# A change to a kernel

A Trainium2 kernel in raw Bass. Each change is traced through the code before it is run; then its result is given, and at the end why.

## The inputs

The reference program's inputs, by name, type and shape:

~~~text
x: float32 [8, 768, 32, 32]
L0_conv_W_qkv: float32 [2304, 768]
L0_conv_W_proj: float32 [768, 768]
L0_conv_b_proj: float32 [768]
L1_conv_offset: float32 [48, 2]
~~~

## The kernel

This version passes the check below. Parts that the changes do not touch are left out, as marked.

~~~python
from contextlib import ExitStack
import concourse.bass as bass
from concourse import mybir
F32 = mybir.dt.float32
F16 = mybir.dt.float16
BF16 = mybir.dt.bfloat16
I32 = mybir.dt.int32
ALU = mybir.AluOpType
ACT = mybir.ActivationFunctionType
AX_X = mybir.AxisListType.X
ABSMAX = bass.bass_isa.ReduceOp.absmax
P = 128
def gn_attention_displace(nc, x, w_qkv, w_proj, b_proj, offset, out):
    B, C, H, W = x.shape
    N = H * W
    CT = C // P
    MT = N // P
    HALF = 512
    NH = 12
    HD = C // NH
    NP = NH // 2
    G = 32
    GC = C // G
    F = offset.shape[0]
    FC = C // F
    FPT = P // FC
    MARGIN = H * W + W
    ROW = N + 2 * MARGIN
    EPS = 1e-5
    KV = 2 * C
    PC = 4 * HD
    UQ = MT // 2
    NU = NP * UQ
    RING = 8
    NA_RING = 3
    H_UP = 64.0
    W_TOP = 16384.0
    V_DOWN = 2.0 ** -19
    RND = 12582912.0
    NT = NP * MT * 2
    PU = 2 * CT
    x_t = x.rearrange("b (t p) h w -> b p t (h w)", p=P)
    out_t = out.rearrange("b (t p) h w -> b p t (h w)", p=P)
    def scratch(name, shape, dt=F32):
        return nc.dram_tensor(name, shape, dt, kind="Internal").ap()
# ... lines 46 to 51 left out
    with ctx:
        def sb(name, shape, dt=F32):
            return ctx.enter_context(nc.sbuf_tensor(name, shape, dt))
        def sem(name):
            return ctx.enter_context(nc.semaphore(name))
# ... lines 57 to 88 left out
        def small(parts, *shape):
            n = 1
            for k in shape:
                n *= k
            v = bt[0:parts, cut_at[0]:cut_at[0] + n]
            cut_at[0] += n
            if len(shape) == 2:
                v = v.rearrange("p (a b) -> p a b", b=shape[1])
            return v
# ... lines 98 to 135 left out
        ps = ctx.enter_context(nc.psum_tensor("ps", [P, 8, HALF], F32))
# ... lines 137 to 139 left out
        D_BANK = 6
# ... lines 141 to 197 left out
        s_r = sem("s_r")
        s_on = sem("s_on")
        s_ohi = sem("s_ohi")
        s_olo = sem("s_olo")
        s_x1in = [sem(f"s_x1in{t}") for t in range(CT)]
        s_xb = sem("s_xb")
# ... lines 204 to 218 left out
        def hold(eng, s):
            eng.sem_inc(s, 1)
        def run(eng, first, body, last):
            first()
            with eng.Fori(0, B - 2) as b:
                body(b, True)
            body(B - 2, False)
            last(B - 1)
        MD = (7, 7, 7, 7, 5, 5)
        ADDS_TO = [0]
        for n in MD:
            ADDS_TO.append(ADDS_TO[-1] + 2 * (n - 1))
        NADD = ADDS_TO[NP]
        def add_count(p, s, m):
            return ADDS_TO[p] + 2 * (max(m, 1) - 1) + s + 1
        def acc_of(p, s):
            return acc[:, (2 * p + s) % NA_RING, :]
        def ring_of(p, s, m):
            return ring[:, ((p * MT + m) * 2 + s) % RING, :]
        def a_count(b, h):
            return b * 48 + 16 * (h // 4 + 1)
        WU = (KV // P + CT) * CT // 3
        WKU = KV // P * CT // 3
        QUARTER = KV // P * C // 4
        def w_unit(u):
            if u < WKU:
                r, k = divmod(u, CT)
                parts = [w[:, k, :].rearrange("p (q two c) -> p q two c", two=2, c=P)[:, r % 2 * 3:r % 2 * 3 + 3, r // 2, :] for w in wkv]
                bank = ps[:, u % 4, 0:3 * P].rearrange("p (q c) -> p q c", c=P)
                return parts, scale[:, 0:1], wkv_nat, k, r, bank
            r, k = divmod(u - WKU, CT)
            parts = [w[:, k, r * 3 * P:(r + 1) * 3 * P].rearrange("p (q c) -> p q c", c=P) for w in wp]
            bank = ps[:, 4 + u % 2, 0:3 * P].rearrange("p (q c) -> p q c", c=P)
            return parts, scale[:, 1:2], wp_nat, k, r, bank
        GCH = 6
        GV = {"x": 3, "y": 1}
        def stats_to_groups(sp, k, b):
            sp.wait_ge(s_stat[k], b + 1)
            sp.dma_start(cs_rows[k].rearrange("(t p) s -> p t s", p=P), mv[k][:, :, :]).then_inc(s_cs[k], 16)
            sp.wait_ge(s_cs[k], b * 16 + 16)
            sp.dma_start(gin[k][:, :, :], cs_rows[k].rearrange("(g c) s -> g c s", c=GC)).then_inc(s_gin[k], 16)
        def stats_out(sp, k, b):
            sp.wait_ge(s_gout[k], b + 1)
            sp.dma_start(gs_rows[k].rearrange("(g c) s -> g c s", c=GC), gout[k][:, :, :]).then_inc(s_gs[k], 16)
        def stats_to_channels(sp, k, b):
            sp.wait_ge(s_gs[k], b * 16 + 16)
            sp.dma_start(rb[k][:, :, :], gs_rows[k].rearrange("(t p) s -> p t s", p=P)).then_inc(s_rb[k], 16)
        def group_var(dve, k, b):
            n = [0]
            def link(ins):
                n[0] += 1
                ins.then_inc(s_gch[k], 1)
                dve.wait_ge(s_gch[k], b * GCH + n[0])
# ... lines 272 to 282 left out
        def group_spread_x(dve, b, up):
            k = "x"
            g = gs[k]
            dve.wait_ge(s_pow[k], b + 1)
            nc.vector.tensor_scalar(gout[k][:, :, 0], gd[k][:, :], 0.0, g[:, 4:5], ALU.mult, ALU.add)
            nc.vector.tensor_scalar(g[:, 5:6], g[:, 1:2], g[:, 4:5], -1.0, ALU.mult, ALU.mult).then_inc(s_gvar[k], 1)
            dve.wait_ge(s_gvar[k], b * GV[k] + 2)
            nc.vector.tensor_scalar(gout[k][:, :, 1], gd[k][:, :], 0.0, g[:, 5:6], ALU.mult, ALU.add).then_inc(s_gvar[k], 1)
            dve.wait_ge(s_gvar[k], b * GV[k] + 3)
            nc.vector.tensor_scalar(gout[k][:, :, :], gout[k][:, :, :], up, None, ALU.mult).then_inc(s_gout[k], 1)
        def group_spread_y(dve, b):
            k = "y"
            g = gs[k]
            nc.vector.tensor_scalar(gout[k][:, :, 1], gd[k][:, :], 0.0, g[:, 1:2], ALU.mult, ALU.add)
            dve.wait_ge(s_pow[k], b + 1)
            nc.vector.tensor_scalar(gout[k][:, :, 0], gd[k][:, :], 0.0, g[:, 4:5], ALU.mult, ALU.add).then_inc(s_gout[k], 1)
        def group_pow(pool, k, b):
            pool.wait_ge(s_gvar[k], b * GV[k] + 1)
            nc.gpsimd.tensor_tensor(gs[k][:, 4:5], gs[k][:, 3:4], mhalf[:, :], ALU.pow).then_inc(s_pow[k], 1)
        @block.sync
        def _(sp):
            def a_write(b, q):
                sp.wait_ge(s_at, b * NP + q + 1)
                sp.dma_start(a_rows[2 * q:2 * q + 2, :].rearrange("h (m n) -> (h m) n", n=P), at[:, :]).then_inc(s_arow, 16)
            def a_broadcast(b, q, later):
                sp.wait_ge(s_arow, (b * NP + q) * 16 + 16)
                if later or q >= 2:
                    hold(sp, s_held_sp)
                    sp.wait_ge(s_exp, b * NT + 2 * MT * (q - 1))
                for h in (2 * q, 2 * q + 1):
                    sp.dma_start(a_sb[:, h % 4, :], a_rows[h:h + 1, :].broadcast_to((P, N))).then_inc(s_a[h % 4], 16)
            def d_rows(b, p):
                sp.wait_ge(s_dsb, b * NP + p + 1)
                for g in range(4):
                    sp.dma_start(dt_sb[32 * g:32 * g + 32, :], d_sb[32 * g:32 * g + 1, :]).then_inc(s_dt, 16)
            def r_write(b, p):
                sp.wait_ge(s_rt, b * NP + p + 1)
                sp.dma_start(r_rows.rearrange("s (a n) -> (s a) n", n=2 * N // P), dt_sb[:, :]).then_inc(s_rrow, 16)
            def r_broadcast(b, p, later):
                sp.wait_ge(s_rrow, (b * NP + p) * 16 + 16)
                if later or p:
                    hold(sp, s_held_sp)
                    sp.wait_ge(s_olo, b * NP + p)
                for s in (0, 1):
                    sp.dma_start(r_t[s * HD:(s + 1) * HD, :],
                                 r_rows[s:s + 1, :].broadcast_to((HD, N))).then_inc(s_r, 16)
# ... lines 329 to 373 left out
            def y_chain(b):
                stats_to_groups(sp, "y", b)
                stats_out(sp, "y", b)
                stats_to_channels(sp, "y", b)
            def body(b, with_next):
                y_chain(b)
                span(b + 1, b, with_next)
            def last(b):
                y_chain(b)
                for t in range(CT):
                    sp.wait_ge(s_gn, b * CT + t + 1)
                    sp.dma_start(shift_rows[t][:, MARGIN:MARGIN + N], tail_g[t]).then_inc(s_gst_tail[t], 16)
                for t in range(CT):
                    sp.wait_ge(s_fin, b * CT + t + 1)
                    sp.dma_start(out_t[b, :, t, :], x1[:, t, :]).then_inc(s_out_last[t], 16)
                for t in range(CT):
                    sp.wait_ge(s_out_last[t], 16)
# ... lines 391 to 393 left out
            def windows(t, dst, s_landed):
                nc.gpsimd.indirect_dma_start(dst, None, shift_rows[t].rearrange("c r -> (c r)").unsqueeze(0),
                                             bass.IndirectOffsetOnAxis(first_i[:, t:t + 1], 1)).then_inc(s_landed, 16)
# ... lines 397 to 439 left out
            def body(b, with_next):
                group_pow(pool, "y", b)
                layer1(b)
                if with_next:
                    group_pow(pool, "x", b + 2)
            def last(b):
                group_pow(pool, "y", b)
                for t in range(CT):
                    pool.wait_ge(s_gst_tail[t], 16)
                    hold(pool, s_held_pool)
                    windows(t, tail_g[t], s_sh_tail[t])
            run(pool, first, body, last)
        @block.scalar
        def _(act):
            def h_first(b, t):
                act.wait_ge(s_hf, b * CT + t + 1)
                nc.scalar.activation(h_sp[:, t, 0, :], y_t[t], ACT.Copy).then_inc(s_hhi, 1)
            def make_h(b):
                act.wait_ge(s_rb["x"], b * 16 + 16)
                act.wait_ge(s_pv, b * (NT // 2))
                act.wait_ge(s_acc, b * NADD)
                for t in range(CT + 1):
                    if t < CT:
                        nc.scalar.activation(y_t[t], x_in[:, t, :], ACT.Identity, bias=rb["x"][:, t, 1:2],
                                             scale=rb["x"][:, t, 0:1]).then_inc(s_hf, 1)
                    if t:
                        h_first(b, t - 1)
            def load_x(b, tiles):
                for t in tiles:
                    act.dma_start(x_in[:, t, :], x_t[b, :, t, :]).then_inc(s_xin[t], 16)
            def v_evict(b, u):
                q, g = divmod(u, UQ)
                act.wait_ge(s_bn, b * NU + u + 1)
                src = ps[:, kv_bank[u % 2], :].rearrange("p (m c) -> p m c", m=2)
                nc.scalar.activation(v_sb[:, q, 2 * g:2 * g + 2, :], src[:, :, 0:P], ACT.Copy, scale=V_DOWN).then_inc(s_vev, 1)
# ... lines 475 to 489 left out
            def d_copy(b, p, later):
                act.wait_ge(s_d, b * NP + p + 1)
                if later or p:
                    act.wait_ge(s_dt, (b * NP + p) * 64)
                nc.scalar.activation(d_sb[:, :], ps[:, D_BANK, :], ACT.Copy).then_inc(s_dsb, 1)
            def add_bias(b, t):
                act.wait_ge(s_x1in[t], b * 16 + 16)
                nc.scalar.activation(x1[:, t, :], x1[:, t, :], ACT.Identity, bias=bias[:, t:t + 1]).then_inc(s_xb, 1)
            def o_first(b, p):
                act.wait_ge(s_on, b * NP + p + 1)
                nc.scalar.activation(o_sp[:, p, 0, :], r_t, ACT.Copy).then_inc(s_ohi, 1)
            def middle_tap(b, t):
                act.wait_ge(s_sh, (b * CT + t + 1) * 16)
                if t:
                    act.wait_ge(s_fin, b * CT + t)
                nc.scalar.activation(t_t, g_t, ACT.Copy, scale=taps[:, t, 1, 1:2]).then_inc(s_tap, 1)
            def phase_a(b, beside=None):
                for u in range(2 * UQ - 1):
                    v_evict(b, u)
                    if beside is not None:
                        beside(u)
# ... lines 511 to 540 left out
            def span_end(b, later):
                d_copy(b, NP - 1, later)
                add_bias(b, CT - 2)
                o_first(b, NP - 1)
                add_bias(b, CT - 1)
            def weight_first(u):
                parts, sc, t, k, r, bank = w_unit(u)
                act.wait_ge(s_wt, u + 1)
                nc.scalar.activation(parts[0], bank, ACT.Copy, scale=sc).then_inc(s_whi, 1)
            def beside_a(u):
                if u == 2:
                    act.wait_ge(s_scale, 2)
                if u >= 2:
                    weight_first(WKU + 2 * (u - 2))
                    weight_first(WKU + 2 * (u - 2) + 1)
            def beside_span(p, m):
                if (p, m) == (0, 0):
                    for w in range(2 * (2 * UQ - 1 - 2), WU - WKU):
                        weight_first(WKU + w)
                if (p, m) == (1, 0):
                    act.wait_ge(s_sub, 1)
                    nc.scalar.activation(taps[:, :, :, :], taps[:, :, :, :], ACT.Exp, scale=-2.0).then_inc(s_tapexp, 1)
# ... lines 563 to 576 left out
            def body(b, with_next):
                span_end(b, True)
                make_h(b + 1)
                phase_a(b + 1)
                span(b + 1, b, with_next)
            def last(b):
                span_end(b, True)
                for t in range(CT):
                    act.wait_ge(s_sh_tail[t], 16)
                    if t >= 2:
                        act.wait_ge(s_fin, b * CT + t - 1)
                    nc.scalar.activation(tail_t[t % 2], tail_g[t], ACT.Copy, scale=taps[:, t, 1, 1:2]).then_inc(s_tap, 1)
            run(act, first, body, last)
        @block.vector
        def _(dve):
            def channel_stats(k, t, j, src):
                nc.vector.bn_stats(bst[k][:, t, j, :], src[:, t, j * HALF:(j + 1) * HALF]).then_inc(s_bst[k], 1)
            def channel_aggregate(k, b):
                dve.wait_ge(s_bst[k], b * PU + PU)
                hold(dve, s_held_dve)
                for t in range(CT):
                    ins = nc.vector.bn_aggr(mv[k][:, t, :], bst[k][:, t, :, :].rearrange("p j s -> p (j s)"))
                ins.then_inc(s_stat[k], 1)
            def x_stats(b, tiles):
                for t in tiles:
                    dve.wait_ge(s_xin[t], b * 16 + 16)
                    for j in (0, 1):
                        channel_stats("x", t, j, x_in)
            def h_second(b, t):
                dve.wait_ge(s_hhi, b * CT + t + 1)
                nc.vector.tensor_tensor(h_sp[:, t, 1, :], y_t[t], h_sp[:, t, 0, :], ALU.subtract).then_inc(s_hlo, 1)
            def kv_stats(b, u):
                q, g = divmod(u, UQ)
                dve.wait_ge(s_kv, b * NU + u + 1)
                for m in (0, 1):
                    for c in range(4):
                        lo = m * 2 * P + c * HD
                        ins = nc.vector.bn_stats(st[:, 2 * g + m, c, :], ps[:, kv_bank[u % 2], lo:lo + HD])
                ins.then_inc(s_bn, 1)
# ... lines 616 to 628 left out
            def k_max(b, q, later):
                dve.wait_ge(s_ktp, b * NP + q + 1)
                if later or q:
                    dve.wait_ge(s_arow, (b * NP + q) * 16)
                nc.vector.tensor_reduce(kmx1[:, :], ps_kt, AX_X, ALU.max).then_inc(s_kch, 1)
                nc.vector.tensor_copy(at[:, :], ps_at).then_inc(s_at, 1)
                dve.wait_ge(s_kch, b * NP + q + 1)
                nc.vector.tensor_scalar(kdiag[:, :], ident[0:2, 0:2], kmx1[:, 0:1], None, ALU.mult).then_inc(s_kdiag, 1)
            def k_scales(b, q):
                dve.wait_ge(s_kmp, b * NP + q + 1)
                nc.vector.tensor_tensor(coef[:, 2 * q:2 * q + 2, :], m2[:, 2:4, :],
                                        ps_km.unsqueeze(2).broadcast_to((P, 2, MT)), ALU.subtract).then_inc(s_cch, 1)
                dve.wait_ge(s_cch, b * NP + q + 1)
                nc.vector.tensor_scalar(coef[:, 2 * q:2 * q + 2, :], coef[:, 2 * q:2 * q + 2, :], var_f8[:, 0:1], 0.0,
                                        ALU.mult, ALU.min).then_inc(s_coef, 1)
# ... lines 644 to 657 left out
            def d_reciprocal(b, p):
                dve.wait_ge(s_dt, (b * NP + p) * 64 + 64)
                nc.vector.reciprocal(dt_sb[:, :], dt_sb[:, :]).then_inc(s_rt, 1)
            def o_normalise(b, p):
                dve.wait_ge(s_r, (b * NP + p) * 32 + 32)
                r2 = r_t.rearrange("p (a n) -> p a n", a=2)
                k = o_bank[p % 2]
                nc.vector.tensor_tensor(r2, ps[:, k:k + 2, :], r2, ALU.mult).then_inc(s_on, 1)
            def o_second(b, p):
                dve.wait_ge(s_ohi, b * NP + p + 1)
                nc.vector.tensor_tensor(o_sp[:, p, 1, :], r_t, o_sp[:, p, 0, :], ALU.subtract).then_inc(s_olo, 1)
            def masks_y(b):
                dve.wait_ge(s_rb["y"], b * 16 + 16)
                nc.vector.tensor_tensor(mask_y[:, :, :], mask[:, :, :], rb["y"][:, :, 0:1].broadcast_to((P, CT, W)),
                                        ALU.mult).then_inc(s_msk, 1)
            def gn(b, t, dst, wait_taps=True):
                if t == 0:
                    dve.wait_ge(s_msk, b + 1)
                elif wait_taps:
                    dve.wait_ge(s_pch, b * 4 * CT + 4 * (t - 1) + 2)
                nc.vector.scalar_tensor_tensor(dst.rearrange("p (y x) -> p y x", x=W),
                                               x1[:, t, :].rearrange("p (y x) -> p y x", x=W), rb["y"][:, t, 1:2],
                                               mask_y[:, t:t + 1, :].broadcast_to((P, H, W)),
                                               ALU.subtract, ALU.mult).then_inc(s_gn, 1)
            def taps_y(b, t, src, mid):
                sh = src.rearrange("p (y x) -> p y x", x=W)
                tp = mid.rearrange("p (y x) -> p y x", x=W)
                ky = taps[:, t, 1, :]
                n = b * 4 * CT + 4 * t
                dve.wait_ge(s_tap, b * CT + t + 1)
                nc.vector.scalar_tensor_tensor(tp[:, 1:H, :], sh[:, 0:H - 1, :], ky[:, 0:1], tp[:, 1:H, :],
                                               ALU.mult, ALU.add).then_inc(s_pch, 1)
                dve.wait_ge(s_pch, n + 1)
                nc.vector.scalar_tensor_tensor(tp[:, 0:H - 1, :], sh[:, 1:H, :], ky[:, 2:3], tp[:, 0:H - 1, :],
                                               ALU.mult, ALU.add).then_inc(s_pch, 1)
# ... lines 693 to 787 left out
                    if u:
                        dve.wait_ge(s_x1, b * PU + u)
                        channel_stats("y", (u - 1) // 2, (u - 1) % 2, x1)
                dve.wait_ge(s_x1, b * PU + PU)
                channel_stats("y", CT - 1, 1, x1)
                channel_aggregate("y", b)
            def first():
                n = [0]
                def link(ins):
                    n[0] += 1
                    ins.then_inc(s_set, 1)
                    dve.wait_ge(s_set, n[0])
                def weights_max(q, dst, src):
                    dve.wait_ge(s_wabs, q + 1)
                    nc.vector.tensor_reduce(dst, src, AX_X, ALU.max).then_inc(s_wmax, 1)
                def weight_second(u):
                    parts, sc, t, kt, r, bank = w_unit(u)
                    dve.wait_ge(s_whi, u + 1)
                    nc.vector.scalar_tensor_tensor(parts[1], bank, sc, parts[0], ALU.mult, ALU.subtract).then_inc(s_wlo, 1)
                def weights_scale(k):
                    dve.wait_ge(s_wall, k + 1)
                    link(nc.vector.tensor_reduce(inv[:, k:k + 1], wmax_all[k], AX_X, ALU.max))
                    link(nc.vector.tensor_scalar(inv[:, k:k + 1], inv[:, k:k + 1], 1e-30, 1.0 / W_TOP, ALU.max, ALU.mult))
                    nc.vector.reciprocal(scale[:, k:k + 1], inv[:, k:k + 1]).then_inc(s_scale, 1)
                    dve.wait_ge(s_scale, k + 1)
                for q in range(4):
                    weights_max(q, wmax[0][:, q:q + 1], wkv_abs[:, q * QUARTER:(q + 1) * QUARTER])
                x_stats(0, range(1))
                weights_scale(0)
                link(nc.vector.tensor_scalar(var_f[:, :], inv[:, 0:1], inv[:, 0:1], 1.0 / ((HD - 1) * H_UP * H_UP), ALU.mult, ALU.mult))
                link(nc.vector.tensor_scalar(var_f8[:, :], var_f[:, :], float(HD) ** -0.5, None, ALU.mult))
                x_stats(0, range(1, CT))
                channel_aggregate("x", 0)
                for u in range(WKU // 2):
                    weight_second(u)
                group_var(dve, "x", 0)
                group_spread_x(dve, 0, H_UP)
                for u in range(WKU // 2, WKU):
                    weight_second(u)
                for t in range(CT):
                    h_second(0, t)
                weights_max(4, wmax[1], wp_abs)
                def displacements():
                    dve.wait_ge(s_small_in, 16 * (1 + CT * FPT))
                    dve.wait_ge(s_const, 4)
                    link(nc.vector.tensor_scalar(offc, offc, 64.0, 4096.0, ALU.mult, ALU.min))
                    link(nc.vector.tensor_scalar(offc, offc, -4096.0, None, ALU.max))
                    link(nc.vector.tensor_scalar(offi, offc, RND, None, ALU.add))
                    link(nc.vector.tensor_scalar(offi, offi, RND, None, ALU.subtract))
                    link(nc.vector.tensor_tensor(offc, offc, offi, ALU.subtract))
                    for j in range(3):
                        link(nc.vector.tensor_scalar(taps[:, :, :, j], offc, float(j - 1), None, ALU.add))
                    nc.vector.tensor_tensor(taps[:, :, :, :], taps[:, :, :, :], taps[:, :, :, :], ALU.mult).then_inc(s_sub, 1)
                def normalise_taps():
                    dve.wait_ge(s_tapexp, 1)
                    for t in range(CT):
                        link(nc.vector.tensor_reduce(tsum[:, t, :], taps[:, t, :, :], AX_X, ALU.add))
                    link(nc.vector.reciprocal(tsum, tsum))
                    for j in range(3):
                        link(nc.vector.tensor_tensor(taps[:, :, :, j], taps[:, :, :, j], tsum, ALU.mult))
                def masks():
                    for t in range(CT):
                        link(nc.vector.tensor_scalar(mask[:, t, :], cols, offi[:, t, 0:1], 0.0, ALU.add, ALU.is_ge))
                        link(nc.vector.tensor_scalar(mask2[:, t, :], cols, offi[:, t, 0:1], float(W - 1), ALU.add, ALU.is_le))
                    link(nc.vector.tensor_tensor(mask[:, :, :], mask[:, :, :], mask2, ALU.mult))
                def window_starts():
                    link(nc.vector.tensor_scalar(offw, offi, float(-W), float(W), ALU.max, ALU.min))
                    link(nc.vector.tensor_scalar(rows, rows, float(ROW), None, ALU.mult))
                    link(nc.vector.scalar_tensor_tensor(first_f, offw[:, :, 1], float(-W), rows, ALU.mult, ALU.add))
                    link(nc.vector.scalar_tensor_tensor(first_f, first_f, float(MARGIN), offw[:, :, 0], ALU.add, ALU.subtract))
                    nc.vector.tensor_copy(first_i[:, :], first_f).then_inc(s_starts, 1)
                def beside_a(u):
                    if u == 1:
                        weights_scale(1)
                        link(nc.vector.tensor_scalar(proj_f[:, :], inv[:, 0:1], inv[:, 1:2], 1.0 / (H_UP * V_DOWN), ALU.mult, ALU.mult))
                    if u >= 2:
                        weight_second(WKU + 2 * (u - 2))
                        weight_second(WKU + 2 * (u - 2) + 1)
                def beside_span(p, m):
                    if (p, m) == (0, 0):
                        for w in range(2 * (2 * UQ - 1 - 2), WU - WKU):
                            weight_second(WKU + w)
                    for at_, stage in (((0, 3), displacements), ((0, 7), window_starts), ((1, 3), normalise_taps), ((1, 7), masks)):
                        if (p, m) == at_:
                            stage()
                phase_a(0, None, beside_a)
                span(0, None, True, beside_span)
                dve.wait_ge(s_starts, 1)
            def body(b, with_next):
                group_end(b, True)
                phase_a(b + 1, b)
                span(b + 1, b, with_next)
            def last(b):
                group_end(b, False)
                group_var(dve, "y", b)
                group_spread_y(dve, b)
                masks_y(b)
                for t in range(CT):
                    gn(b, t, tail_g[t], False)
                for t in range(CT):
                    taps_y(b, t, tail_g[t], tail_t[t % 2])
                    taps_x(b, t, tail_t[t % 2])
            run(dve, first, body, last)
        @block.tensor
        def _(pe):
            def kv_unit(b, u, later):
                q, g = divmod(u, UQ)
                if u >= 2:
                    pe.wait_ge(s_bn, b * NU + u - 1)
                    pe.wait_ge(s_vev, b * NU + u - 1)
                elif later:
                    pe.wait_ge(s_x1, b * PU - 5 + u)
                else:
                    pe.wait_ge(s_wlo, WKU)
                for half in (0, 1):
                    m = 2 * g + half
                    for k in range(CT):
                        if u == 0 and half == 0:
                            pe.wait_ge(s_hlo, b * CT + k + 1)
                        for n, (hp, wpart) in enumerate(((0, 0), (0, 1), (1, 0))):
                            last = nc.tensor.matmul(ps[:, kv_bank[u % 2], half * 2 * P:(half + 1) * 2 * P],
                                                    h_sp[:, k, hp, m * P:(m + 1) * P],
                                                    wkv[wpart][:, k, q * 2 * P:(q + 1) * 2 * P],
                                                    start=(k == 0 and n == 0), stop=(k == CT - 1 and n == 2))
                last.then_inc(s_kv, 1)
            def k_transpose(b, q):
                pe.wait_ge(s_kmx, b * NP + q + 1)
                nc.tensor.transpose(ps_at, av[:, :, :].rearrange("p s m -> p (s m)"), ident[:, :])
                nc.tensor.transpose(ps_kt, kmx[:, :], ident[:, :]).then_inc(s_ktp, 1)
            def k_spread(b, q):
                pe.wait_ge(s_kdiag, b * NP + q + 1)
                nc.tensor.matmul(ps_km, ones[0:2, :], kdiag[:, :], start=True, stop=True).then_inc(s_kmp, 1)
            def denominators(tiles, start, stop):
                for j in (0, 1):
                    for s in (0, 1):
                        g = 2 * s + j
                        last = nc.tensor.matmul(ps[32 * g:32 * g + 32, D_BANK, :], ones[:, 0:32],
                                                tiles[s][:, j * HALF:(j + 1) * HALF], start=start, stop=stop)
                return last
            def weigh(b, p, m, later):
                if m == 0:
                    if p == 0 and later:
                        pe.wait_ge(s_x1, b * PU)
                    if p == 1 and later:
                        pe.wait_ge(s_on, b * NP)
                    if p == 1 and not later:
                        pe.wait_ge(s_wlo, WU)
                    if p >= 2:
                        pe.wait_ge(s_on, b * NP + p - 1)
                pe.wait_ge(s_exp, b * NT + (p * MT + m) * 2 + 2)
                for j in (0, 1):
                    for s in (0, 1):
                        last = nc.tensor.matmul(
                            ps[s * HD:(s + 1) * HD, o_bank[p % 2] + j, :],
                            v_sb[:, p, m, s * HD:(s + 1) * HD],
                            ring_of(p, s, m)[:, j * HALF:(j + 1) * HALF],
                            start=(m == 0), stop=(m == MT - 1))
                if m >= MD[p]:
                    if m == MD[p] and (later or p):
                        pe.wait_ge(s_dsb, b * NP + p)
                    last = denominators([ring_of(p, s, m) for s in (0, 1)], m == MD[p], False)
                last.then_inc(s_pv, 1)
            def project(b, u, ks):
                t, j = divmod(u, 2)
                for k in ks:
                    for n, (wpart, op) in enumerate(((0, 0), (1, 0), (0, 1))):
                        last = nc.tensor.matmul(ps[:, pj_bank[u % 6], :], wp[wpart][:, k, t * P:(t + 1) * P],
                                                o_sp[:, k, op, j * HALF:(j + 1) * HALF],
                                                start=(k == 0 and n == 0), stop=(k == CT - 1 and n == 2))
                if k == CT - 1:
                    last.then_inc(s_pj, 1)
            def phase_a(b, later, beside=None):
                for u in range(2 * UQ):
                    kv_unit(b, u, later)
                    if beside is not None:
                        beside(u)
                    if u == UQ:
                        k_transpose(b, 0)
                    if u == UQ + 1:
                        k_spread(b, 0)
            def span(b, later):
                for p in range(NP):
                    nxt = (p + 2) * UQ
                    for m in range(MT):
                        if m in (0, 4) and p <= 3:
                            kv_unit(b, nxt + m // 2, later)
                            kv_unit(b, nxt + m // 2 + 1, later)
                        if m == 0 and p <= 4:
                            k_transpose(b, p + 1)
                        weigh(b, p, m, later)
                        if m == 2 and p <= 4:
                            k_spread(b, p + 1)
                        if p == NP - 1 and m in (3, 5):
                            if m == 3:
                                pe.wait_ge(s_vev, b * NU + NU)
                                pe.wait_ge(s_olo, b * NP + NP - 2)
                            project(b, (m - 3) // 2, range(CT - 2))
                    pe.wait_ge(s_acc, b * NADD + ADDS_TO[p + 1])
                    denominators([acc_of(p, s) for s in (0, 1)], False, True).then_inc(s_d, 1)
            def phase_c(b):
                pe.wait_ge(s_olo, b * NP + NP - 1)
                for u in (0, 1):
                    project(b, u, [CT - 2])
                for u in range(2, 6):
                    if u == 5:
                        pe.wait_ge(s_dsb, b * NP + NP)
                    project(b, u, range(CT - 1))
                pe.wait_ge(s_olo, b * NP + NP)
                for u in range(6):
                    project(b, u, [CT - 1])
                for u in range(6, PU):
                    pe.wait_ge(s_x1, b * PU + u - 5)
                    project(b, u, range(CT))
            def transpose_weights(u):
                parts, sc, nat, k, r, bank = w_unit(u)
                for q in range(3):
                    last = nc.tensor.transpose(bank[:, q, :], nat[:, 3 * r + q, k * P:(k + 1) * P], ident[:, :])
                last.then_inc(s_wt, 1)
            def beside_a(u):
                if u >= 2:
                    for w in (2 * (u - 2), 2 * (u - 2) + 1):
                        if w == 0:
                            pe.wait_ge(s_wp_in, 16)
                        if w >= 2:
                            pe.wait_ge(s_wlo, WKU + w - 1)
                        transpose_weights(WKU + w)
            def first():
                pe.wait_ge(s_ident, 2)
                for u in range(WKU):
                    if u % (WKU // 4) == 0:
                        pe.wait_ge(s_wkv_in[u // (WKU // 4)], 16)
                    if u >= 4:
                        pe.wait_ge(s_wlo, u - 3)
                    transpose_weights(u)
                pe.wait_ge(s_const, 4)
                phase_a(0, False, beside_a)
                span(0, False)
            def body(b, with_next):
                phase_c(b)
                phase_a(b + 1, True)
                span(b + 1, True)
            def last(b):
                phase_c(b)
            run(pe, first, body, last)
_INS = ["x", "L0_conv_W_qkv", "L0_conv_W_proj", "L0_conv_b_proj", "L1_conv_offset"]
def kernel(**inputs):
    import numpy as np
    import concourse.bacc as bacc
    from concourse.bass_utils import run_bass_kernel_spmd
    nc = bacc.Bacc("TRN2", target_bir_lowering=False, num_devices=1)
    arrays, args = {}, []
    for name in _INS:
        a = np.ascontiguousarray(inputs[name])
        arrays[f"in_{name}"] = a
        args.append(nc.dram_tensor(f"in_{name}", a.shape, mybir.dt.from_np(a.dtype), kind="ExternalInput").ap())
    y = nc.dram_tensor("out", inputs["x"].shape, F32, kind="ExternalOutput").ap()
    gn_attention_displace(nc, *args, y)
    r = run_bass_kernel_spmd(nc, [arrays], core_ids=[0])
    return r.results[0]["out"]
~~~

## The check

Each version is built for the chip and then run in the instruction-level simulator with its race detector on. The run must end, and the outputs must be finite and agree with the reference within bounds. A version can fail by a data race, a semaphore race, a deadlock, NaN or inf, wrong values, a read of memory that it has not written, or a refusal by the build. The simulator fills memory that was never written with NaN and refuses most reads of bytes that still belong to an earlier tile.

## Change 1, to the kernel above

~~~diff
--- before.py
+++ after.py
@@ -985,13 +985,13 @@
                     pe.wait_ge(s_acc, b * NADD + ADDS_TO[p + 1])
                     denominators([acc_of(p, s) for s in (0, 1)], False, True).then_inc(s_d, 1)
             def phase_c(b):
-                pe.wait_ge(s_olo, b * NP + NP - 1)
-                for u in (0, 1):
-                    project(b, u, [CT - 2])
                 for u in range(2, 6):
                     if u == 5:
                         pe.wait_ge(s_dsb, b * NP + NP)
-                    project(b, u, range(CT - 1))
+                    project(b, u, range(CT - 2))
+                pe.wait_ge(s_olo, b * NP + NP - 1)
+                for u in range(6):
+                    project(b, u, [CT - 2])
                 pe.wait_ge(s_olo, b * NP + NP)
                 for u in range(6):
                     project(b, u, [CT - 1])
~~~

### Trace

1. The diff has one hunk, in the tensor queue's `phase_c`. The wait `s_olo >= b * NP + NP - 1` and the k = CT-2 products of units 0 and 1 leave the front. Units 2 to 5 now run first, over `range(CT - 2)`. Then come the moved wait and k = CT-2 for units 0 to 5. Touched: `ps[:, pj_bank[u % 6], :]`, `o_sp`, `wp`, `s_olo`; the `s_dsb` wait stays before unit 5.

2. Sizes: `MD` has six entries and NP = NH // 2 = 6. C = 12·HD, and a pair of heads fills the 128 partitions of o_sp, so HD = 64, C = 768, CT = 6 and PU = 12. `range(CT - 2)` is k = 0..3.

3. Does a product read o_sp too early? Units 2 to 5 read k = 0..3. In `span`, at p = 5, m = 3, the queue has met `pe.wait_ge(s_olo, b * NP + NP - 2)`, count 4 for b = 0, so `o_second` of p = 0..3 has finished. k = 4 follows the wait for 5, and k = 5 the wait for 6. Operand data is covered.

4. Is each sum still whole? Units 0 and 1 get k = 0..3 in span, 4 after the wait, 5 last. Units 2 to 5 get 0..3, 4, 5. `start` is set only at k = 0, n = 0, `stop` at k = 5, n = 2. Each open unit has its own bank, so no start clears another unit's written bits. `s_pj` still rises in order 0..5, since only k = 5 increments it. No count changes.

5. Which banks do units 2 to 5 write? The `pj_bank` line is left out, but the waits locate it. For the next image, `kv_unit` u = 0, 1 waits for `b * PU - 5 + u`, which covers units 6 and 7 of the previous image; these use entries 0 and 1, so those are the kv banks. Unit 5 waits for `s_dsb`, the copy out of `D_BANK`, so entry 5 is bank 6. `weigh` at p = 0 waits for `s_x1 >= b * PU`, so the projection uses o_bank[0]'s banks. At p = 1 it waits only for `s_on`, so o_bank[1] is apart.

6. Kv takes two banks, O four, D one; one bank remains for the k transposes. Entries 2, 3 and 4 must therefore take o_bank[0], o_bank[0]+1 and the spare. At least two of units 2 to 4 land on the banks that held O of even p.

7. Who last uses o_bank[0]? `weigh` with p = 4 writes it (4 % 2 = 0), and `o_normalise(b, 4)` reads `ps[:, k:k + 2, :]` on the vector queue, then raises `s_on` to b * 6 + 5. In the old code `s_olo >= b * 6 + 5` came first: `o_second(4)` follows `o_first(4)`, which waits for that `s_on`. The removed wait thus released the banks as well as the data.

8. Does another printed wait release them? `weigh` at p = 5 waits for `s_on >= b * NP + 4`, which is only p = 3. Its `s_dsb >= b * NP + 5` is the copy of p = 4's denominators, which precedes its reciprocal, two DMA trips and the normalisation. `s_olo >= 4` is p = 3 again. None reaches `o_normalise(4)`.

9. Could `s_exp` for (5, 7), or the last `s_acc`, imply it through queue order? That needs `o_first(4)` before the last exponentials, or `o_normalise(4)` before the last adds. Those lines (exps, add_up, both span bodies) are left out, so this stays open. The chain after p = 4 passes through three DMA legs, each with a fixed cost near 2 µs by the Trainium skill's DMA page, which favours a late place; and `weigh` states the analogous `s_on` wait explicitly.

10. If nothing hidden orders them, unit 2's `start=True` matmul overwrites O of p = 4 while the vector engine may be reading it. The Trainium skill's PSUM page says a TensorE write and a VectorE read on one bank and quadrant collide without arbitration. Full-partition outputs share every quadrant.

11. Other places: unit 5 keeps its `s_dsb` guard. The spare bank's last use feeds `coef` before the last pair's exponentials. No circular wait appears: `o_second(4)` needs none of the moved products.

12. The forecast is a data race on o_bank[0], between units 2 to 4 and `o_normalise(b, 4)`, first in image 0's `phase_c`. The remaining doubt is an order hidden in the omitted span lines. Values and deadlock rank below it.

Verdict before the run: it fails with a data race (chance of passing: 29 in 100).

### Result

The version failed with a data race.

~~~text
PsumBankConflict: PSUM bank conflict (core 0): PE WRITE(ps) and the earlier DVE READ(ps) both use PSUM bank 2, partitions 0-31, and nothing orders them: the earlier instruction is DVE instruction #458 and engine PE is only synchronized with DVE instructions through #457.
Prior Instruction I-3407 : DVE TensorTensor wait:S[s_r]>=160 out=[dt.float32@bt_set+3072:[[6144, 128], [1, 1024]]] in=[dt.float32@ps_set+1024:[[4096, 128], [1, 1024]], dt.float32@bt_set+3072:[[6144, 128], [1, 1024]]] op=AluOpType.mult  update:S[s_on]++1
Current Instruction I-7070 :  PE Matmult out=[dt.float32@ps_set+1024:[[4096, 128], [1, 512]]] in=[dt.float16@xv_set+12288:[[24576, 128], [1, 512]], dt.float16@wp_hi_set+128:[[4608, 128], [1, 128]]] start_tensor_calc=True stop_tensor_calc=False tile_size=(128, 128) tile_position=(0, 0) 
~~~

## Trying a fix

Step 7 found this fault. In the message, bank 2 is o_bank[0]; `s_r>=160` marks `o_normalise(0, 4)`, DVE #458; the PE write is unit 2's `start=True` product. A repair must supply `s_on >= b * NP + NP - 1` before unit 2, leaving `s_olo` late.

~~~diff
--- before.py
+++ after.py
@@ -986,4 +986,5 @@
                     denominators([acc_of(p, s) for s in (0, 1)], False, True).then_inc(s_d, 1)
             def phase_c(b):
+                pe.wait_ge(s_on, b * NP + NP - 1)
                 for u in range(2, 6):
                     if u == 5:
~~~

The new wait puts `o_normalise(b, 4)`, which reads both banks of o_bank[0], before units 2 to 4, while k = 4 still follows the later `s_olo` wait. The fifth count needs no `phase_c` product, so no circular wait appears. The sixth `s_on` increment follows the fifth on the vector queue, so the semaphore stays ordered. Small doubt remains over the spare bank's last reader, in partly omitted lines; its earlier `s_exp` chain should cover it. Chance of passing: 94 in 100.

The patched version passed the check.

The run confirms that the added wait cures the race and that no semaphore fault or deadlock follows; the patched version was not run on a chip. The change's late `s_olo` wait stays, but no unit of `phase_c` can now start before `o_normalise(b, 4)` ends, unit 5 and the spare bank's unit included. In the try's cause, "the PE write is unit 2's" is likely, not shown: `wp_hi_set+128` gives t = 1, unit 2 or 3, and `pj_bank` is left out.

## Why change 1 failed

The deciding rule is the checker's, printed in the message: two engines' accesses to one PSUM bank and partitions need an order between them, and the Trainium skill's PSUM page agrees. Before the change, `s_olo` at count 5 gave it through `o_second`, `o_first` and `s_on`. The repair waits for the increment that the reading instruction itself carries. On a chip. A collision, or O overwritten before it is normalised, could follow (not run).

The trace in hindsight. The forecast was right; steps 7 and 8 decided it. Step 5 is false in "At p = 1 it waits only for `s_on`, so o_bank[1] is apart": `s_exp` is awaited there too, and the queue had already met `s_x1` at `b * PU` at p = 0, so the separation does not follow. Steps 4 to 6 inferred `pj_bank` and `o_bank`, whose lines are left out, from the printed waits; the message settles banks 2 and 3 for p = 4, and bank 2 for unit 2 or 3. Step 9's open doubt is settled: no left-out line orders the read before the write. Step 11 on the spare bank rested on left-out exponential lines; the patched version passed with that order.

To carry over. When matmuls are moved ahead of a wait, check whether that wait also proved, directly or through a chain of other engines, that the last access of another engine to their PSUM banks had finished, and not only that their operands were ready.
